# A change to a kernel

A Trainium2 kernel in raw Bass. Each change is traced through the code before it is run; then its result is given, and at the end why.

## The inputs

The reference program's inputs, by name, type and shape:

~~~text
L0_attn_x: float32 [4, 1024, 128]
L0_attn_phazor_init_re: float32 [128]
L0_attn_phazor_init_im: float32 [128]
L0_attn_phazor_angle: float32 [128]
L0_attn_ln_minus_ln_phazor_abs: float32 [128]
L0_attn_last_conv_re: float32 [128]
L0_attn_last_conv_im: float32 [128]
L0_attn_ln_phazor_scale: float32 [128]
L0_ffn_w_gate: float32 [352, 128]
L0_ffn_w_up: float32 [352, 128]
L0_ffn_w_down: float32 [128, 352]
~~~

## The kernel

This version passes the check below. Parts that the changes do not touch are left out, as marked.

~~~python
import math
import concourse.bass as bass
from concourse import mybir
from contextlib import ExitStack
def build(nc, x_in, params_in, w_in, out):
    F32, BF16, I32 = mybir.dt.float32, mybir.dt.bfloat16, mybir.dt.int32
    ALU = mybir.AluOpType
    ACT = mybir.ActivationFunctionType
    X_AXIS = mybir.AxisListType.X
    B, L, D = x_in.shape
    P = 128
    I = w_in.shape[1] - 6 * P
    NCH = 3
    ROWS = [min(P, I - P * c) for c in range(NCH)]
    CUT = [min(P * c, I - P) for c in range(NCH)]
    TWICE = P * (NCH - 1) - CUT[-1]
    BLK = 16
    TG = 4
    PAIR = 2
    GT = TG * P
    HALVES = L // GT
    NG = B * HALVES
    NT = B * L // P
    NP = NT // PAIR
    XB = D // BLK
    HB = I // BLK
    WB = w_in.shape[1] // BLK
    HBP = PAIR * HB
    XBG = TG * XB
    GU = 2 * NCH * P
    FIRST = 4
    TINY = 1e-12
    NUDGE = 1.0 + 2.0 ** -22
    K = 2.0 ** 22
    FLOOR = 1.5 * K
    BEND = 2.0 ** 23 / 12
    BASE = 2.0 ** 24 / 3
    ROUND = 1.5 * 2.0 ** 23
# ... lines 39 to 41 left out
    with ctx:
        def sb(name, shape, dt=F32):
            return ctx.enter_context(nc.sbuf_tensor(name, shape, dt))
        def ps(name, shape):
            return ctx.enter_context(nc.psum_tensor(name, shape, F32))
        def sem(name):
            return ctx.enter_context(nc.semaphore(name))
        x_all = sb("x_all", [P, NT, D])
        par = sb("par", [P, 7])
        w_raw = sb("w_raw", [P, WB * BLK])
        w_q = sb("w_q", [P, WB * BLK])
        w_v = sb("w_v", [P, GU])
        w_sq = sb("w_sq", [P, GU], BF16)
        w_big = sb("w_big", [P, GU], BF16)
        w_amax = sb("w_amax", [P, WB])
        w_scale = sb("w_scale", [P, WB])
        w_inv = sb("w_inv", [P, WB])
# ... lines 59 to 61 left out
        ident = sb("ident", [P, P])
        plus = sb("plus", [P, P], BF16)
        minus = sb("minus", [P, P], BF16)
# ... lines 65 to 111 left out
        ps_u = ps("ps_u", [P, 2 * PAIR, 512])
        ps_g = ps("ps_g", [P, 512])
        ps_x = ps("ps_x", [P, 512])
        ps_h = ps("ps_h", [P, 512])
        ps_o = ps("ps_o", [P, 512])
# ... lines 117 to 122 left out
        s_signs = sem("signed_idents_ready")
# ... lines 124 to 128 left out
        s_dcol = sem("decay_columns_in_psum")
# ... lines 130 to 135 left out
        s_diag = sem("diagonals_ready")
# ... lines 137 to 141 left out
        s_turned = sem("state_turned")
        s_wstep = sem("w_quant_step")
        s_wv = sem("w_over_scale")
        s_wsq = sem("w_squared")
        s_wbig = sem("w_big_ready")
        s_wr = sem("w_rounded")
        s_winv = sem("w_inverses_ready")
        s_wq = sem("gate_up_quantised")
        s_dv = sem("w_down_over_scale")
# ... lines 151 to 160 left out
        s_stats = sem("ln_ready")
        s_xn = sem("xn_tiles_ready")
        s_xam = sem("x_amax_ready")
        s_xrc = sem("first_x_inverses")
# ... lines 165 to 201 left out
        def blocks(ap):
            return ap.rearrange("p (b e) -> p b e", e=BLK)
        def spread(ap):
            return ap.unsqueeze(2).to_broadcast([ap.shape[0], ap.shape[1], BLK])
        def flat(t):
            return t.rearrange("p j n -> p (j n)")
        def col(n):
            return vec[:, n:n + 1]
        def p(n):
            return par[:, n:n + 1]
        theta, decay, gate, neg_gate = col(2), col(10), col(11), col(12)
        first_re, first_im, neg_turn = col(18), col(19), col(20)
        base_c, quarter_c, round_c, unround_c, tiny_c, neg_tiny_c = (consts[:, n:n + 1] for n in range(6))
        X_COLS = slice(HBP, HBP + XBG)
        def in_tiles(t):
            return t[:, :].rearrange("d (p j) -> d j p", j=TG)
        def slot(q):
            return ps_u[:, q % 2 * PAIR:(q % 2 + 1) * PAIR, :]
        def in_slot(q, j0=0, j1=PAIR):
            return slot(q)[:, j0:j1, 0:I]
        def slot_blocks(q, j0=0, j1=PAIR):
            return in_slot(q, j0, j1).rearrange("p j (b e) -> p j b e", e=BLK)
        def maxima(q):
            return slot(q)[:, 0, I:I + HBP + XBG]
        def sums(count):
            return [ps_h[:, k * count:(k + 1) * count] for k in range(5)]
        def decay_row(q, j):
            return slot(q)[:, j, 511:512].to_broadcast([P, GT])
        def pair_scales(t, j0=0, j1=PAIR):
            a = t[:, j0 * HB:j1 * HB].rearrange("p (j b) -> p j b", b=HB).unsqueeze(3)
            return a.to_broadcast([P, j1 - j0, HB, BLK])
        def x_scale(g):
            return den_x[g][:, :] if g < FIRST else den[(2 * g - 5) % 4][:, X_COLS]
        def x_inverse(g):
            return inv_x[g][:, :] if g < FIRST else inv[1][:, X_COLS]
        def with_x(q):
            return q % 2 == 1 and FIRST <= (q + 5) // 2 < NG
        def hq_blocks(q, j0=0, j1=PAIR):
            return hq[q % 3][:, j0:j1, :].rearrange("p j (b e) -> p j b e", e=BLK)
        def hn_blocks(q, j0=0, j1=PAIR):
            return hn[q % 3][:, j0:j1, :].rearrange("p j (b e) -> p j b e", e=BLK)
        def w_bank(n):
            return ps_u[:, n, 0:NCH * D]
        def w_cols(n):
            return slice(n * NCH * D, (n + 1) * NCH * D)
        LAST = NP - 1
        SETTLED = 4
        def n_late(q):
            return min(max(q + 1 - SETTLED, 0), LAST - SETTLED)
        def inverted(q):
            return 2 * (q + 1) - n_late(q)
        def parts(q):
            return ((0, PAIR),) if q < LAST else tuple((j, j + 1) for j in range(PAIR))
        def done(q, n=None):
            return q + 1 if q < LAST else LAST + 1 + (PAIR - 1 if n is None else n)
        def x_parts(g):
            return ((0, GT // 2), (GT // 2, GT)) if g == 0 else ((0, GT),)
        def x_done(g, n=1):
            return g + 1 + n
        @block.sync
        def _(sp):
            for g in range(NG):
                if g == FIRST - 1:
                    sp.dma_start(w_raw[:, :], w_in[:, :]).then_inc(s_w, 16)
                sp.dma_start(x_all[:, g * TG:(g + 1) * TG, :], x_tiles[g]).then_inc(s_x[g], 16)
            for g in range(NG - 1):
# ... lines 268 to 275 left out
        def _(pool):
# ... lines 277 to 288 left out
            def v_step(ins):
                n_v[0] += 1
                ins.then_inc(s_vec, 1)
                pool.wait_ge(s_vec, n_v[0])
            LN2_HI = 0.693145751953125
            LN2_LO = math.log(2.0) - LN2_HI
            def decay_chain():
                pool.wait_ge(s_dexp, 1)
                v_step(pool.tensor_tensor(col(3), col(0), p(V_SC), ALU.mult))
                v_step(pool.tensor_scalar(col(4), col(3), 87.0, -87.0, ALU.min, ALU.max))
                v_step(pool.tensor_scalar(col(5), col(4), 1.0 / math.log(2.0), ROUND, ALU.mult, ALU.add))
                v_step(pool.tensor_scalar(col(6), col(5), 1.0, -ROUND, ALU.mult, ALU.add))
                v_step(pool.tensor_scalar(col(7), col(6), LN2_HI, None, ALU.mult))
                v_step(pool.tensor_tensor(col(7), col(7), col(4), ALU.subtract))
                v_step(pool.tensor_scalar(col(8), col(6), LN2_LO, col(7), ALU.mult, ALU.add))
                v_step(pool.tensor_scalar(expo[:, :], col(6), -(2.0 ** 23), 127 * 2.0 ** 23, ALU.mult, ALU.add))
                v_step(pool.tensor_scalar(col(9), col(8), 1.0 / math.factorial(7), 1.0 / math.factorial(6),
                                          ALU.mult, ALU.add))
                for n in range(5, -1, -1):
                    if n == 4:
                        part_turns()
                    v_step(pool.tensor_scalar(col(9), col(9), col(8), 1.0 / math.factorial(n), ALU.mult, ALU.add))
                v_step(pool.tensor_tensor(decay, col(9), expo[:, :].bitcast(F32), ALU.mult))
                v_step(pool.tensor_scalar(gate, decay, -1.0, 1.0, ALU.mult, ALU.add))
                pool.tensor_scalar(neg_gate, gate, -1.0, None, ALU.mult).then_inc(s_decay, 1)
            def part_turns():
                pool.wait_ge(s_whole, 2)
                pool.tensor_tensor(turns[:, :], turns[:, :], whole[:, :], ALU.subtract).then_inc(s_frac, 1)
            def first_state():
                pool.wait_ge(s_sin, 1)
                pool.wait_ge(s_cos, 1)
                pool.tensor_tensor(col(14), p(V_LASTI), sin_t[:, 1:2], ALU.mult).then_inc(s_init, 1)
                pool.tensor_tensor(col(15), p(V_LASTI), cos_t[:, 1:2], ALU.mult).then_inc(s_init, 1)
                pool.tensor_tensor(col(16), p(V_LASTR), cos_t[:, 1:2], ALU.mult).then_inc(s_init, 1)
                pool.tensor_tensor(col(17), p(V_LASTR), sin_t[:, 1:2], ALU.mult).then_inc(s_init, 1)
                pool.wait_ge(s_init, 4)
                pool.tensor_tensor(first_re, col(16), col(14), ALU.subtract).then_inc(s_init, 1)
                pool.tensor_tensor(first_im, col(17), col(15), ALU.add).then_inc(s_init, 1)
                pool.tensor_scalar(neg_turn, sin_t[:, GT:GT + 1], -1.0, None, ALU.mult).then_inc(s_init, 1)
            def divide_x(g, n, c0, c1):
                if g < FIRST:
                    pool.wait_ge(s_xrc, 2 * g + 2)
                else:
                    pool.wait_ge(s_rc, inverted(2 * g - 5))
                if g >= 3:
                    pool.wait_ge(s_xqT, x_done(g - 3))
                pool.tensor_tensor(blocks(xv[g % 3][:, c0:c1]), blocks(xn[g % 3][:, c0:c1]),
                                   spread(x_inverse(g)[:, c0 // BLK:c1 // BLK]), ALU.mult).then_inc(s_xv, 1)
            def shift_x(g, n, c0, c1):
                pool.wait_ge(s_xbig, x_done(g, n))
                pool.tensor_tensor(xt[g % 2][:, c0:c1], xbig[g % 2][:, c0:c1], xv[g % 3][:, c0:c1],
                                   ALU.subtract).then_inc(s_xt, 1)
            def shift_back_x(g, n, c0, c1):
                pool.wait_ge(s_xt, x_done(g, n))
                pool.tensor_tensor(xt[g % 2][:, c0:c1], xbig[g % 2][:, c0:c1], xt[g % 2][:, c0:c1],
                                   ALU.subtract).then_inc(s_xr, 1)
            def scale_x(g, n, c0, c1):
                pool.wait_ge(s_xr, x_done(g, n))
                pool.tensor_tensor(blocks(xv[g % 3][:, c0:c1]), blocks(xt[g % 2][:, c0:c1]),
                                   spread(x_scale(g)[:, c0 // BLK:c1 // BLK]), ALU.mult).then_inc(s_xq, 1)
            def divide_down():
                pool.wait_ge(s_winv, 1)
                pool.tensor_tensor(blocks(wd_v[:, :]), blocks(w_raw[:, GU:]), spread(w_inv[:, GU // BLK:]),
                                   ALU.mult).then_inc(s_dv, 1)
            def scale_down():
                pool.wait_ge(s_drc, 1)
                pool.tensor_tensor(blocks(w_q[:, GU:]), blocks(wd_r[:, :]), spread(w_scale[:, GU // BLK:]),
                                   ALU.mult).then_inc(s_dq, 1)
# ... lines 357 to 364 left out
            def demodulate_re(g):
                demodulate(g, in_re, u_re, s_ure, s_gre, 1)
            def demodulate_im(g):
                demodulate(g, in_im, u_im, s_uim, s_gim, 2)
# ... lines 369 to 376 left out
            def modulate_re(g):
                modulate(g, out_re, g_re, s_gre, y_re, s_yre, 1)
            def modulate_im(g):
                modulate(g, out_im, g_im, s_gim, y_im, s_yim, 2)
            def scale_h(q):
                pool.wait_ge(s_hn, done(q))
                if q >= 3:
                    pool.wait_ge(s_hT, PAIR * (q - 2))
                pool.tensor_tensor(hq_blocks(q), hn_blocks(q), pair_scales(den[q % 4]),
                                   ALU.mult).then_inc(s_hq, 1)
            decay_chain()
            for n, (c0, c1) in enumerate(x_parts(0)):
                divide_x(0, n, c0, c1)
            for n, (c0, c1) in enumerate(x_parts(0)):
                shift_x(0, n, c0, c1)
                shift_back_x(0, n, c0, c1)
                scale_x(0, n, c0, c1)
            divide_down()
            first_state()
            divide_x(1, 1, 0, GT)
            shift_x(1, 1, 0, GT)
            shift_back_x(1, 1, 0, GT)
            scale_x(1, 1, 0, GT)
            demodulate_re(0)
            demodulate_im(0)
            scale_h(0)
            divide_x(2, 1, 0, GT)
            scale_down()
            demodulate_re(1)
            shift_x(2, 1, 0, GT)
            shift_back_x(2, 1, 0, GT)
            scale_x(2, 1, 0, GT)
            modulate_re(0)
            modulate_im(0)
            pool.wait_ge(s_wTc, 3)
            pool.memset(wd_T[0:TWICE, NCH - 1, :], 0.0).then_inc(s_wcut, 1)
            demodulate_im(1)
            scale_h(1)
# ... lines 415 to 446 left out
        def _(act):
            act.dma_start(par[:, :], params_in[:, :]).then_inc(s_par, 16)
            act.wait_ge(s_ident, 1)
            act.mul(plus[:, :], ident[:, :], 1.0).then_inc(s_signs, 1)
            act.mul(minus[:, :], ident[:, :], -1.0).then_inc(s_signs, 1)
            act.wait_ge(s_par, 16)
            act.activation(col(0), p(V_LND), ACT.Exp).then_inc(s_dexp, 1)
            act.activation(silu[0][:, 0, 0:1], p(V_LND), ACT.Silu)
            TURN = 2 * math.pi * (1 - 2.0 ** -22)
            def whole_turns():
                act.wait_ge(s_const, 6)
                act.wait_ge(s_turns, 1)
                act.activation(whole[:, :], turns[:, :], ACT.Identity, bias=round_c).then_inc(s_whole, 1)
                act.wait_ge(s_whole, 1)
                act.activation(whole[:, :], whole[:, :], ACT.Identity, bias=unround_c).then_inc(s_whole, 1)
            def sine():
                act.wait_ge(s_frac, 1)
                act.activation(sin_t[:, :], turns[:, :], ACT.Sin, scale=TURN).then_inc(s_sin, 1)
                act.activation(fold[:, :], turns[:, :], ACT.Abs).then_inc(s_fold, 1)
            def cosine():
                act.wait_ge(s_fold, 1)
                act.activation(cos_t[:, :], fold[:, :], ACT.Sin, bias=quarter_c, scale=-TURN).then_inc(s_cos, 1)
            def diagonals():
                act.wait_ge(s_ident, 1)
                act.mul(diag[0][:, :], ident[:, :], p(V_CR)).then_inc(s_diag, 1)
                act.mul(diag[1][:, :], ident[:, :], p(V_CI)).then_inc(s_diag, 1)
                act.wait_ge(s_diag, 1)
                act.mul(diag[2][:, :], diag[0][:, :], -1.0).then_inc(s_diag, 1)
            def copy_in_table(n):
                act.wait_ge(s_tab, n + 1)
                act.copy((in_re, in_im)[n][:, :], ps_o[:, :]).then_inc(s_intab, 1)
            def out_tables():
                act.wait_ge(s_decay, 1)
                act.wait_ge(s_sin, 1)
                act.wait_ge(s_cos, 1)
                act.mul(out_re[:, :], cos_t[:, 0:GT], gate).then_inc(s_outtab, 1)
                act.mul(out_im[:, :], sin_t[:, 0:GT], neg_gate).then_inc(s_outtab, 1)
            def turn_state(g):
# ... lines 485 to 494 left out
                act.activation(turned[:, b, 0:1], re, ACT.Identity, scale=cos_c,
                               bias=turned[:, b, 2:3]).then_inc(s_turned, 1)
                act.wait_ge(s_part, 2 * b + 2)
                act.activation(turned[:, b, 1:2], re, ACT.Identity, scale=sin_c,
                               bias=turned[:, b, 3:4]).then_inc(s_turned, 1)
            def decay_columns():
                act.wait_ge(s_decay, 1)
                for q in range(2):
                    for j in range(PAIR):
                        act.copy(slot(q)[:, j, 511:512], decay).then_inc(s_dcol, 1)
            def big_w(n):
                cols = w_cols(n)
                act.wait_ge(s_wv, 1)
                act.activation(w_sq[:, cols], w_v[:, cols], ACT.Square, scale=math.sqrt(BEND)).then_inc(s_wsq, 1)
                act.wait_ge(s_wsq, n + 1)
                act.activation(w_big[:, cols], w_sq[:, cols], ACT.Identity, bias=base_c).then_inc(s_wbig, 1)
            def copy_weight(n):
                src, dst = ((ps_u[:, 3, :], wg_T[:, :]), (ps_h, wu_T[:, :]), (ps_o, flat(wd_T[:, :, :])))[n]
                act.wait_ge(s_wT, n + 1)
                act.copy(dst, src[:, 0:dst.shape[1]]).then_inc(s_wTc, 1)
            def big_down():
                act.wait_ge(s_dv, 1)
                act.activation(wd_sq[:, :], wd_v[:, :], ACT.Square, scale=math.sqrt(BEND)).then_inc(s_dsq, 1)
                act.wait_ge(s_dsq, 1)
                act.activation(wd_big[:, :], wd_sq[:, :], ACT.Identity, bias=base_c).then_inc(s_dbig, 1)
            def copy_rounded_down():
                act.wait_ge(s_dr, 1)
                act.copy(wd_r[:, :], ps_o[:, 0:I]).then_inc(s_drc, 1)
            def normalise(g, j0, j1):
                if g >= 3 and j0 == 0:
                    act.wait_ge(s_xv, x_done(g - 3))
                    act.wait_ge(s_xnT, g - 2)
                    act.wait_ge(s_xam, g - 2)
                for j in range(j0, j1):
                    t = g * TG + j
                    act.activation(xn[g % 3][:, j * D:(j + 1) * D], x_all[:, t, :], ACT.Identity,
                                   scale=rstd[:, t:t + 1], bias=shift[:, t:t + 1]).then_inc(s_xn, 1)
            def big_x(g, n, c0, c1):
                act.wait_ge(s_xv, x_done(g, n))
                if g >= 1:
                    act.wait_ge(s_xbig, x_done(g - 1))
                act.activation(xsq[:, c0:c1], xv[g % 3][:, c0:c1], ACT.Square,
                               scale=math.sqrt(BEND)).then_inc(s_xsq, 1)
                act.wait_ge(s_xsq, x_done(g, n))
                if g >= 2:
                    act.wait_ge(s_xr, x_done(g - 2))
                act.activation(xbig[g % 2][:, c0:c1], xsq[:, c0:c1], ACT.Identity, bias=base_c).then_inc(s_xbig, 1)
            def copy_xnT(g):
                act.wait_ge(s_xnT, g + 1)
                if g >= 2:
                    act.wait_ge(s_ure, g - 1)
                    act.wait_ge(s_uim, g - 1)
                act.copy(in_tiles(xn_T[g % 2]), ps_x[:, :].rearrange("d (j p) -> d j p", j=TG)).then_inc(s_xnTc, 1)
            def copy_xqT(g, n, c0, c1):
                act.wait_ge(s_xqT, x_done(g, n))
                if g >= 2:
                    act.wait_ge(s_up, TG * (g - 1))
                act.copy(xq_T[g % 2][:, c0:c1], ps_x[:, c0:c1]).then_inc(s_xqTc, 1)
            def silu_tile(t):
                q, j = t // PAIR, t % PAIR
                act.wait_ge(s_gate, t + 1)
                if q >= 2 and j == 0:
                    act.wait_ge(s_h, q - 1)
                act.activation(silu[q % 2][:, j, :], ps_g[:, 0:I], ACT.Silu).then_inc(s_silu, 1)
            def copy_hT(t):
                act.wait_ge(s_hT, t + 1)
                if t >= 3:
                    act.wait_ge(s_down, t - 2)
                act.copy(hq_T[t % 3][:, :], ps_h[:, 0:NCH * P]).then_inc(s_hTc, 1)
            def big_h(q, n, j0, j1):
                act.wait_ge(s_hv, done(q, n))
                act.activation(big[q % 2][:, j0:j1, :], in_slot(q, j0, j1), ACT.Abs, scale=K).then_inc(s_big, 1)
            def scales(q):
                n = HBP + (XBG if with_x(q) else 0)
                act.wait_ge(s_ham, q + 1)
                if with_x(q):
                    g = (q + 5) // 2
                    act.wait_ge(s_xam, g + 1)
                    act.wait_ge(s_xq, x_done(g - 2))
                act.activation(above[:, 0:n], maxima(q)[:, 0:n], ACT.Relu, scale=NUDGE / 6,
                               bias=neg_tiny_c).then_inc(s_above, 1)
                act.wait_ge(s_above, n_late(q))
                act.wait_ge(s_hq, q - 3)
                act.activation(den[q % 4][:, 0:n], above[:, 0:n], ACT.Identity, bias=tiny_c).then_inc(s_den, 1)
            def copy_out(g):
                act.wait_ge(s_down, TG * (g + 1))
                act.copy(flat(x_all[:, g * TG:(g + 1) * TG, :]), ps_o[:, :]).then_inc(s_oc, 1)
            (n0, (a0, a1)), (n1, (b0, b1)) = enumerate(x_parts(0))
            whole_turns()
            diagonals()
            sine()
            act.wait_ge(s_stats, 1)
            normalise(0, 0, TG)
            cosine()
            normalise(1, 0, PAIR)
            decay_columns()
            big_x(0, n0, a0, a1)
            big_w(0)
            big_w(1)
            big_x(0, n1, b0, b1)
            copy_weight(0)
            copy_xqT(0, n0, a0, a1)
            copy_weight(1)
            silu_tile(0)
            normalise(1, PAIR, TG)
            silu_tile(1)
            copy_in_table(0)
            copy_xqT(0, n1, b0, b1)
            silu_tile(2)
            big_x(1, 1, 0, GT)
            big_h(0, 0, 0, PAIR)
            copy_in_table(1)
            silu_tile(3)
            copy_xnT(0)
            act.wait_ge(s_stats, 2)
            normalise(2, 0, TG)
            copy_xqT(1, 1, 0, GT)
            big_down()
            silu_tile(4)
            copy_xnT(1)
            silu_tile(5)
            copy_rounded_down()
            out_tables()
            big_h(1, 0, 0, PAIR)
            big_x(2, 1, 0, GT)
            normalise(3, 0, TG)
# ... lines 621 to 683 left out
        def _(pe):
            pe.wait_ge(s_ident, 1)
            def warm(bank, n):
                for _n in range(n):
                    pe.transpose(bank[:, 0:P], ident[:, :], ident[:, :])
            def copy_w():
                pe.wait_ge(s_wv, 1)
                pe.wait_ge(s_dcol, 2 * PAIR)
                for n in range(2):
                    pe.matmul(w_bank(n), ident[:, :], w_v[:, w_cols(n)], start=True, stop=False)
            def round_w(n):
                pe.wait_ge(s_signs, 2)
                pe.wait_ge(s_wbig, n + 1)
                pe.matmul(w_bank(n), plus[:, :], w_big[:, w_cols(n)], start=False, stop=False)
                pe.matmul(w_bank(n), minus[:, :], w_big[:, w_cols(n)], start=False, stop=True).then_inc(s_wr, 1)
            def round_down():
                pe.wait_ge(s_dbig, 1)
                pe.wait_ge(s_intab, 2)
                pe.matmul(ps_o[:, 0:I], ident[:, :], wd_v[:, :], start=True, stop=False)
                pe.matmul(ps_o[:, 0:I], plus[:, :], wd_big[:, :], start=False, stop=False)
                pe.matmul(ps_o[:, 0:I], minus[:, :], wd_big[:, :], start=False, stop=True).then_inc(s_dr, 1)
            def turn_weight(n):
                if n < 2:
                    pe.wait_ge(s_wq, n + 1)
                else:
                    pe.wait_ge(s_dq, 1)
                for c in range(NCH):
                    if n < 2:
                        dst = (ps_u[:, 3, :], ps_h)[n]
                        w = w_q[0:ROWS[c], (n * NCH + c) * D:(n * NCH + c + 1) * D]
                        m = pe.transpose(dst[:, c * P:c * P + ROWS[c]], w, ident[0:ROWS[c], 0:ROWS[c]])
                    else:
                        w = w_q[:, 2 * NCH * D + CUT[c]:2 * NCH * D + CUT[c] + P]
                        m = pe.transpose(ps_o[:, c * P:(c + 1) * P], w, ident[:, :])
                m.then_inc(s_wT, 1)
            def turn_xn(g):
                pe.wait_ge(s_xn, TG * (g + 1))
                pe.wait_ge(s_xqTc, x_done(g))
                for j in range(TG):
                    m = pe.transpose(ps_x[:, j * P:(j + 1) * P], xn[g % 3][:, j * D:(j + 1) * D], ident[:, :])
                m.then_inc(s_xnT, 1)
            def turn_xq(g, n, c0, c1):
                pe.wait_ge(s_xq, x_done(g, n))
                if g > 0:
                    pe.wait_ge(s_xnTc, g)
                for c in range(c0, c1, P):
                    m = pe.transpose(ps_x[:, c:c + P], xv[g % 3][:, c:c + P], ident[:, :])
                m.then_inc(s_xqT, 1)
            def x_cols(t):
                return xq_T[t // TG % 2][:, t % TG * P:(t % TG + 1) * P]
            def gate_tile(t):
                if t == 0:
                    pe.wait_ge(s_wTc, 1)
                    pe.wait_ge(s_xqTc, 1)
                elif t == PAIR:
                    pe.wait_ge(s_xqTc, 2)
                elif t % TG == 0:
                    pe.wait_ge(s_xqTc, x_done(t // TG))
                if t > 0:
                    pe.wait_ge(s_silu, t)
                pe.matmul(ps_g[:, 0:I], x_cols(t), wg_T[:, :], start=True, stop=True).then_inc(s_gate, 1)
            def up_tile(t):
                q, j = t // PAIR, t % PAIR
                if t == 0:
                    pe.wait_ge(s_wTc, 2)
                    pe.wait_ge(s_dcol, 2 * PAIR)
                if q >= 2 and j == 0:
                    pe.wait_ge(s_hn, done(q - 2))
                pe.matmul(slot(q)[:, j, 0:I], x_cols(t), wu_T[:, :], start=True, stop=True).then_inc(s_up, 1)
            def up_pair(q):
                for j in range(PAIR):
                    up_tile(q * PAIR + j)
            def in_table(n):
                (d0, d1) = ((diag[0], diag[1]), (diag[1], diag[2]))[n]
                if n == 0:
                    pe.wait_ge(s_diag, 3)
                    pe.wait_ge(s_sin, 1)
                    pe.wait_ge(s_cos, 1)
                else:
                    pe.wait_ge(s_intab, 1)
                pe.matmul(ps_o[:, :], d0[:, :], cos_t[:, 0:GT], start=True, stop=False)
                pe.matmul(ps_o[:, :], d1[:, :], sin_t[:, 0:GT], start=False, stop=True).then_inc(s_tab, 1)
# ... lines 766 to 788 left out
            def sum_down(t, o):
                pe.wait_ge(s_hTc, t + 1)
                if t == 0:
                    pe.wait_ge(s_wcut, 1)
                for c in range(NCH):
                    m = pe.matmul(o, hq_T[t % 3][:, c * P:(c + 1) * P], wd_T[:, c, :],
                                  start=False, stop=(c == NCH - 1))
                m.then_inc(s_down, 1)
            def out_cols(t):
                return ps_o[:, t % TG * P:(t % TG + 1) * P]
            warm(ps_o, 16)
            pe.wait_ge(s_diag, 3)
            warm(ps_o, 24)
            in_table(0)
            copy_w()
            for n in range(2):
                round_w(n)
            turn_weight(0)
            turn_xq(0, 0, 0, GT // 2)
            turn_weight(1)
            gate_tile(0)
            up_tile(0)
            gate_tile(1)
            up_tile(1)
            turn_xq(0, 1, GT // 2, GT)
            gate_tile(2)
            in_table(1)
            turn_xn(0)
            for q in range(NP):
                a, b = 2 * q - 4, 2 * q - 3
                if q < LAST:
# ... lines 820 to 823 left out
                    turn_xq(q // 2 + 1, 1, 0, GT)
                if q < LAST:
                    up_pair(q + 1)
                if q in (0, 2):
                    turn_xq(q // 2 + 1, 1, 0, GT)
                if q + 1 < LAST and (q < SETTLED or q % 2 == 1):
                    gate_tile(2 * q + 4)
# ... lines 831 to 834 left out
                    sum_down(b, out_cols(b))
                if q % 2 == 0 and q // 2 + 1 < NG:
                    turn_xn(q // 2 + 1)
                if q == 0:
                    round_down()
                if q >= SETTLED and q % 2 == 0 and q + 1 < LAST:
                    gate_tile(2 * q + 4)
                if q >= 1:
# ... lines 843 to 853 left out
            pe.wait_ge(s_xnTc, NG)
            pe.wait_ge(s_silu, NT)
            for n in range(PAIR):
                sum_parts(NT - 2 + n, ends[n])
# ... lines 858 to 863 left out
        def _(dve):
            def theta_step(n):
                dve.wait_ge(s_par, 16)
                if n == 0:
                    dve.tensor_tensor(col(1), p(V_ANG), p(V_SC), ALU.mult).then_inc(s_theta, 1)
                else:
                    dve.wait_ge(s_theta, 1)
                    dve.tensor_scalar(theta, col(1), 1.0 / (2 * math.pi), None, ALU.mult).then_inc(s_theta, 1)
            def moments(t0, t1):
                for t in range(t0, t1):
                    if t % TG == 0:
                        dve.wait_ge(s_x[t // TG], 16)
                    dve.bn_stats(bn[:, t, :], x_all[:, t, :]).then_inc(s_bn, 1)
            n_ln = [0]
            def stats_view(n):
                g0, g1 = ((0, 2), (2, NG))[n]
                return (slice(g0 * TG, g1 * TG), *sums((g1 - g0) * TG))
            def variance(n):
                ts, means, rests, gaps, var, part = stats_view(n)
                dve.wait_ge(s_bn, (2 * TG, NT)[n])
                if n == 1:
                    dve.wait_ge(s_wTc, 2)
                n0 = n_ln[0]
                dve.tensor_reduce(means, bn[:, ts, 1:5:3], X_AXIS, ALU.add).then_inc(s_ln, 1)
                dve.tensor_reduce(rests, bn[:, ts, 2:6:3], X_AXIS, ALU.add).then_inc(s_ln, 1)
                dve.wait_ge(s_ln, n0 + 1)
                for dst in (gaps, apart[:, ts]):
                    dve.scalar_tensor_tensor(dst, means, 0.5, bn[:, ts, 1], ALU.mult, ALU.subtract).then_inc(s_ln, 1)
                dve.wait_ge(s_ln, n0 + 2)
                dve.tensor_scalar(within[:, ts], rests, 1.0 / D, 1e-5, ALU.mult, ALU.add).then_inc(s_ln, 1)
                dve.wait_ge(s_ln, n0 + 5)
                dve.tensor_tensor(gaps, gaps, apart[:, ts], ALU.mult).then_inc(s_ln, 1)
                dve.wait_ge(s_ln, n0 + 6)
                dve.tensor_tensor(var, gaps, within[:, ts], ALU.add).then_inc(s_ln, 1)
                n_ln[0] += 7
            def guess(n):
                ts, means, rests, gaps, var, part = stats_view(n)
                dve.wait_ge(s_ln, n_ln[0])
                dve.tensor_scalar(rstd[:, ts].bitcast(I32), var.bitcast(I32), -0.5, float(0x5f3759df),
                                  ALU.mult, ALU.add).then_inc(s_ln, 1)
                n_ln[0] += 1
            def root(n, k):
                ts, means, rests, gaps, var, part = stats_view(n)
                dve.wait_ge(s_ln, n_ln[0])
                if k == 0:
                    dve.tensor_tensor(part, var, rstd[:, ts], ALU.mult).then_inc(s_ln, 1)
                elif k == 1:
                    dve.scalar_tensor_tensor(part, part, -0.5, rstd[:, ts], ALU.mult, ALU.mult).then_inc(s_ln, 1)
                else:
                    dve.scalar_tensor_tensor(rstd[:, ts], part, 1.5, rstd[:, ts], ALU.add,
                                             ALU.mult).then_inc(s_ln, 1)
                n_ln[0] += 1
            def offset(n):
                ts, means, rests, gaps, var, part = stats_view(n)
                dve.wait_ge(s_ln, n_ln[0])
                dve.scalar_tensor_tensor(shift[:, ts], means, -0.5, rstd[:, ts], ALU.mult,
                                         ALU.mult).then_inc(s_stats, 1)
            def scale_of_w():
                dve.wait_ge(s_w, 16)
                dve.tensor_reduce(w_amax[:, :], blocks(w_raw[:, :]), X_AXIS, ALU.max,
                                  apply_absolute_value=True).then_inc(s_wstep, 1)
                dve.wait_ge(s_wstep, 1)
                dve.tensor_scalar(w_inv[:, :], w_amax[:, :], NUDGE / 6, TINY, ALU.mult, ALU.max).then_inc(s_wstep, 1)
                dve.tensor_scalar(w_scale[:, :], w_amax[:, :], 1.0 / 6 / NUDGE, TINY / NUDGE, ALU.mult,
                                  ALU.max).then_inc(s_wstep, 1)
                dve.wait_ge(s_wstep, 2)
                dve.reciprocal(w_inv[:, :], w_inv[:, :]).then_inc(s_winv, 1)
            def divide_w():
                dve.wait_ge(s_winv, 1)
                dve.tensor_tensor(blocks(w_v[:, :]), blocks(w_raw[:, 0:GU]), spread(w_inv[:, 0:GU // BLK]),
                                  ALU.mult).then_inc(s_wv, 1)
            def scale_w(n):
                dve.wait_ge(s_wr, n + 1)
                dve.tensor_tensor(blocks(w_q[:, w_cols(n)]), blocks(w_bank(n)),
                                  spread(w_scale[:, n * NCH * XB:(n + 1) * NCH * XB]), ALU.mult).then_inc(s_wq, 1)
            def x_amax(g, dst):
                dve.wait_ge(s_xn, TG * (g + 1))
                dve.tensor_reduce(dst, blocks(xn[g % 3][:, :]), X_AXIS, ALU.max,
                                  apply_absolute_value=True).then_inc(s_xam, 1)
            def place_of_x(g):
                return ps_h[:, 512 - XBG:512] if g < 2 else maxima(g - 1)[:, X_COLS]
            def first_x_amax(g):
                x_amax(g, place_of_x(g))
            def first_x_scale(g):
                dve.wait_ge(s_xam, g + 1)
                dve.tensor_scalar(den_x[g][:, :], place_of_x(g), NUDGE / 6, TINY * NUDGE, ALU.mult,
                                  ALU.max).then_inc(s_xrc, 1)
            def first_x_inverse(g):
                dve.wait_ge(s_xrc, 2 * g + 1)
                dve.reciprocal(inv_x[g][:, :], den_x[g][:, :]).then_inc(s_xrc, 1)
            def scale_of_first_x(g):
                first_x_amax(g)
                first_x_scale(g)
                first_x_inverse(g)
            def product(q):
                dve.wait_ge(s_silu, PAIR * (q + 1))
                dve.wait_ge(s_up, PAIR * (q + 1))
                dve.tensor_tensor(in_slot(q), silu[q % 2][:, :, :], in_slot(q), ALU.mult).then_inc(s_h, 1)
            def amax_h(q):
                dve.wait_ge(s_h, q + 1)
                dve.tensor_reduce(maxima(q)[:, 0:HBP].rearrange("p (j b) -> p j b", b=HB), slot_blocks(q),
                                  X_AXIS, ALU.max, apply_absolute_value=True).then_inc(s_ham, 1)
            def scales(q, x):
                scale_only(q, x)
                inverse_only(q, x)
            def scale_only(q, x):
                n = HBP + (XBG if x else 0)
                dve.wait_ge(s_ham, q + 1)
                if x:
                    g = (q + 5) // 2
                    dve.wait_ge(s_xam, g + 1)
                    dve.wait_ge(s_xv, x_done(g - 1))
                    dve.wait_ge(s_xq, x_done(g - 2))
                dve.tensor_scalar(den[q % 4][:, 0:n], maxima(q)[:, 0:n], NUDGE / 6, TINY * NUDGE, ALU.mult,
                                  ALU.max).then_inc(s_rc, 1)
            def inverse_only(q, x):
                n = HBP + (XBG if x else 0)
                dve.wait_ge(s_rc, inverted(q) - 1)
                dve.reciprocal(inv[q % 2][:, 0:n], den[q % 4][:, 0:n]).then_inc(s_rc, 1)
            def inverses(q, x):
                n = HBP + (XBG if x else 0)
                dve.wait_ge(s_den, n_late(q))
                if x:
                    dve.wait_ge(s_xv, x_done((q + 5) // 2 - 1))
                dve.reciprocal(inv[q % 2][:, 0:n], den[q % 4][:, 0:n]).then_inc(s_rc, 1)
            def divide_h(q):
                dve.wait_ge(s_rc, inverted(q))
                for j0, j1 in parts(q):
                    dve.tensor_tensor(slot_blocks(q, j0, j1), slot_blocks(q, j0, j1),
                                      pair_scales(inv[q % 2], j0, j1), ALU.mult).then_inc(s_hv, 1)
            def shift_h(q, n, j0, j1):
                dve.wait_ge(s_big, done(q, n))
                dve.scalar_tensor_tensor(in_slot(q, j0, j1), big[q % 2][:, j0:j1, :], FLOOR, in_slot(q, j0, j1),
                                         ALU.max, ALU.subtract).then_inc(s_ht, 1)
            def shift_back_h(q, n, j0, j1):
                dve.wait_ge(s_ht, done(q, n))
                if q >= 3:
                    dve.wait_ge(s_hq, q - 2)
                dve.scalar_tensor_tensor(hn[q % 3][:, j0:j1, :], big[q % 2][:, j0:j1, :], FLOOR, in_slot(q, j0, j1),
                                         ALU.max, ALU.subtract).then_inc(s_hn, 1)
            def scan(g, q, n, state, u, ready, scanned, made, first):
# ... lines 1005 to 1015 left out
                dve.tensor_tensor_scan(state[g % 2][:, :], row, u[g % 2][:, :], init,
                                       ALU.mult, ALU.add).then_inc(scanned, 1)
            def scan_re(g, q):
                scan(g, q, 0, g_re, u_re, s_ure, s_gre, s_yre, first_re)
            def scan_im(g, q):
                scan(g, q, 1, g_im, u_im, s_uim, s_gim, s_yim, first_im)
            theta_step(0)
# ... lines 1023 to 1028 left out
            moments(8, 9)
            root(0, 1)
            root(0, 2)
            root(0, 0)
            moments(9, 10)
            root(0, 1)
            root(0, 2)
            root(0, 0)
            moments(10, 11)
            root(0, 1)
            root(0, 2)
            moments(11, 12)
            offset(0)
            scale_of_w()
            scale_of_first_x(0)
            divide_w()
            moments(12, 22)
            scale_w(0)
            moments(22, 24)
            scale_w(1)
            moments(24, NT)
            variance(1)
            guess(1)
            first_x_amax(1)
            root(1, 0)
            first_x_scale(1)
            root(1, 1)
            first_x_inverse(1)
            root(1, 2)
            product(0)
            root(1, 0)
            amax_h(0)
            root(1, 1)
            scale_only(0, False)
            root(1, 2)
            inverse_only(0, False)
            root(1, 0)
            divide_h(0)
            root(1, 1)
            root(1, 2)
            offset(1)
            for q in range(1, SETTLED):
                g = q // 2
                shift_h(q - 1, 0, 0, PAIR)
                shift_back_h(q - 1, 0, 0, PAIR)
                product(q)
                amax_h(q)
                if q in (1, 2):
                    scale_of_first_x(q + 1)
                if with_x(q):
                    x_amax((q + 5) // 2, maxima(q)[:, X_COLS])
                scales(q, with_x(q))
                divide_h(q)
                if q == 1 or q == 2:
                    scan_re(g, q)
                if q % 2 == 1:
                    scan_im(g, q)
            for q in range(SETTLED, NP):
                g = q // 2
# ... lines 1088 to 1110 left out
def kernel(L0_attn_x, L0_attn_phazor_init_re, L0_attn_phazor_init_im, L0_attn_phazor_angle,
# ... lines 1112 to 1120 left out
        L0_attn_ln_phazor_scale)], axis=1))
    def chunks(w):
        rows, d = w.shape
        n = -(-rows // 128)
        padded = np.zeros((n * 128, d), w.dtype)
        padded[:rows] = w
        return padded.reshape(n, 128, d).transpose(1, 0, 2).reshape(128, n * d)
# ... lines 1128 to 1132 left out
    aps = [nc.dram_tensor(name, a.shape, F32, kind="ExternalInput").ap() for name, a in ins.items()]
    o = nc.dram_tensor("out", x.shape, F32, kind="ExternalOutput").ap()
# ... lines 1135 to 1138 left out
~~~

## The check

Each version is built for the chip and then run in the instruction-level simulator with its race detector on. The run must end, and the outputs must be finite and agree with the reference within bounds. A version can fail by a data race, a semaphore race, a deadlock, NaN or inf, wrong values, a read of memory that it has not written, or a refusal by the build. The simulator fills memory that was never written with NaN and refuses most reads of bytes that still belong to an earlier tile. The race detector takes semaphore waits and drains, with what follows from them, as order. Queue order serves between TensorE's matmuls and transposes, except in the row-tile case below; on another engine it does not order a compute instruction's write after an earlier compute instruction's read, whatever the distance. It also counts as data races, when nothing orders them, two engines on one PSUM bank and 32-partition quadrant, reads included; two matmuls from different row tiles of one tiling mode into one bank and quadrant; and two Pool instructions in which different Q7 cores both read or both write the same 16 partitions, the cores being counted from each operand's start partition. A wait on an engine's compute instruction covers its earlier compute instructions. Most reads of SBUF or PSUM bytes last written under another tensor's name are refused, padding included.

## Change 1, to the kernel above

~~~diff
--- before.py
+++ after.py
@@ -50,8 +50,6 @@
         par = sb("par", [P, 7])
         w_raw = sb("w_raw", [P, WB * BLK])
         w_q = sb("w_q", [P, WB * BLK])
-        w_v = sb("w_v", [P, GU])
-        w_sq = sb("w_sq", [P, GU], BF16)
         w_big = sb("w_big", [P, GU], BF16)
         w_amax = sb("w_amax", [P, WB])
         w_scale = sb("w_scale", [P, WB])
@@ -142,9 +140,7 @@
         s_turned = sem("state_turned")
         s_wstep = sem("w_quant_step")
         s_wv = sem("w_over_scale")
-        s_wsq = sem("w_squared")
-        s_wbig = sem("w_big_ready")
-        s_wr = sem("w_rounded")
+        s_wabs = sem("w_abs_ready")
         s_winv = sem("w_inverses_ready")
         s_wq = sem("gate_up_quantised")
         s_dv = sem("w_down_over_scale")
@@ -240,10 +236,7 @@
             return hq[q % 3][:, j0:j1, :].rearrange("p j (b e) -> p j b e", e=BLK)
         def hn_blocks(q, j0=0, j1=PAIR):
             return hn[q % 3][:, j0:j1, :].rearrange("p j (b e) -> p j b e", e=BLK)
-        def w_bank(n):
-            return ps_u[:, n, 0:NCH * D]
-        def w_cols(n):
-            return slice(n * NCH * D, (n + 1) * NCH * D)
+        w_v = flat(ps_u[:, :, :])[:, 0:GU]
         LAST = NP - 1
         SETTLED = 4
         def n_late(q):
@@ -305,7 +298,7 @@
                 v_step(pool.tensor_scalar(col(9), col(8), 1.0 / math.factorial(7), 1.0 / math.factorial(6),
                                           ALU.mult, ALU.add))
                 for n in range(5, -1, -1):
-                    if n == 4:
+                    if n == 3:
                         part_turns()
                     v_step(pool.tensor_scalar(col(9), col(9), col(8), 1.0 / math.factorial(n), ALU.mult, ALU.add))
                 v_step(pool.tensor_tensor(decay, col(9), expo[:, :].bitcast(F32), ALU.mult))
@@ -313,6 +306,7 @@
                 pool.tensor_scalar(neg_gate, gate, -1.0, None, ALU.mult).then_inc(s_decay, 1)
             def part_turns():
                 pool.wait_ge(s_whole, 2)
+                pool.wait_ge(s_stats, 1)
                 pool.tensor_tensor(turns[:, :], turns[:, :], whole[:, :], ALU.subtract).then_inc(s_frac, 1)
             def first_state():
                 pool.wait_ge(s_sin, 1)
@@ -387,13 +381,13 @@
             decay_chain()
             for n, (c0, c1) in enumerate(x_parts(0)):
                 divide_x(0, n, c0, c1)
+            divide_down()
             for n, (c0, c1) in enumerate(x_parts(0)):
                 shift_x(0, n, c0, c1)
                 shift_back_x(0, n, c0, c1)
                 scale_x(0, n, c0, c1)
-            divide_down()
+            divide_x(1, 1, 0, GT)
             first_state()
-            divide_x(1, 1, 0, GT)
             shift_x(1, 1, 0, GT)
             shift_back_x(1, 1, 0, GT)
             scale_x(1, 1, 0, GT)
@@ -401,8 +395,8 @@
             demodulate_im(0)
             scale_h(0)
             divide_x(2, 1, 0, GT)
+            demodulate_re(1)
             scale_down()
-            demodulate_re(1)
             shift_x(2, 1, 0, GT)
             shift_back_x(2, 1, 0, GT)
             scale_x(2, 1, 0, GT)
@@ -459,11 +453,10 @@
                 act.activation(whole[:, :], turns[:, :], ACT.Identity, bias=round_c).then_inc(s_whole, 1)
                 act.wait_ge(s_whole, 1)
                 act.activation(whole[:, :], whole[:, :], ACT.Identity, bias=unround_c).then_inc(s_whole, 1)
-            def sine():
+            def sine_and_cosine():
                 act.wait_ge(s_frac, 1)
                 act.activation(sin_t[:, :], turns[:, :], ACT.Sin, scale=TURN).then_inc(s_sin, 1)
                 act.activation(fold[:, :], turns[:, :], ACT.Abs).then_inc(s_fold, 1)
-            def cosine():
                 act.wait_ge(s_fold, 1)
                 act.activation(cos_t[:, :], fold[:, :], ACT.Sin, bias=quarter_c, scale=-TURN).then_inc(s_cos, 1)
             def diagonals():
@@ -499,15 +492,14 @@
                                bias=turned[:, b, 3:4]).then_inc(s_turned, 1)
             def decay_columns():
                 act.wait_ge(s_decay, 1)
+                act.wait_ge(s_wq, 1)
+                act.wait_ge(s_xrc, 4)
                 for q in range(2):
                     for j in range(PAIR):
                         act.copy(slot(q)[:, j, 511:512], decay).then_inc(s_dcol, 1)
-            def big_w(n):
-                cols = w_cols(n)
+            def abs_w():
                 act.wait_ge(s_wv, 1)
-                act.activation(w_sq[:, cols], w_v[:, cols], ACT.Square, scale=math.sqrt(BEND)).then_inc(s_wsq, 1)
-                act.wait_ge(s_wsq, n + 1)
-                act.activation(w_big[:, cols], w_sq[:, cols], ACT.Identity, bias=base_c).then_inc(s_wbig, 1)
+                act.activation(w_big[:, :], w_v, ACT.Abs, scale=K).then_inc(s_wabs, 1)
             def copy_weight(n):
                 src, dst = ((ps_u[:, 3, :], wg_T[:, :]), (ps_h, wu_T[:, :]), (ps_o, flat(wd_T[:, :, :])))[n]
                 act.wait_ge(s_wT, n + 1)
@@ -579,42 +571,39 @@
             def copy_out(g):
                 act.wait_ge(s_down, TG * (g + 1))
                 act.copy(flat(x_all[:, g * TG:(g + 1) * TG, :]), ps_o[:, :]).then_inc(s_oc, 1)
-            (n0, (a0, a1)), (n1, (b0, b1)) = enumerate(x_parts(0))
             whole_turns()
             diagonals()
-            sine()
             act.wait_ge(s_stats, 1)
             normalise(0, 0, TG)
-            cosine()
+            sine_and_cosine()
             normalise(1, 0, PAIR)
+            abs_w()
+            for n, (c0, c1) in enumerate(x_parts(0)):
+                big_x(0, n, c0, c1)
+            normalise(1, PAIR, TG)
+            copy_in_table(0)
+            copy_weight(0)
+            copy_xqT(0, 0, 0, GT // 2)
+            copy_weight(1)
             decay_columns()
-            big_x(0, n0, a0, a1)
-            big_w(0)
-            big_w(1)
-            big_x(0, n1, b0, b1)
-            copy_weight(0)
-            copy_xqT(0, n0, a0, a1)
-            copy_weight(1)
             silu_tile(0)
-            normalise(1, PAIR, TG)
             silu_tile(1)
-            copy_in_table(0)
-            copy_xqT(0, n1, b0, b1)
+            copy_xqT(0, 1, GT // 2, GT)
+            big_x(1, 1, 0, GT)
             silu_tile(2)
-            big_x(1, 1, 0, GT)
+            copy_xnT(0)
+            copy_in_table(1)
             big_h(0, 0, 0, PAIR)
-            copy_in_table(1)
             silu_tile(3)
-            copy_xnT(0)
+            big_down()
+            copy_xqT(1, 1, 0, GT)
             act.wait_ge(s_stats, 2)
             normalise(2, 0, TG)
-            copy_xqT(1, 1, 0, GT)
-            big_down()
             silu_tile(4)
+            silu_tile(5)
             copy_xnT(1)
-            silu_tile(5)
+            out_tables()
             copy_rounded_down()
-            out_tables()
             big_h(1, 0, 0, PAIR)
             big_x(2, 1, 0, GT)
             normalise(3, 0, TG)
@@ -686,16 +675,6 @@
             def warm(bank, n):
                 for _n in range(n):
                     pe.transpose(bank[:, 0:P], ident[:, :], ident[:, :])
-            def copy_w():
-                pe.wait_ge(s_wv, 1)
-                pe.wait_ge(s_dcol, 2 * PAIR)
-                for n in range(2):
-                    pe.matmul(w_bank(n), ident[:, :], w_v[:, w_cols(n)], start=True, stop=False)
-            def round_w(n):
-                pe.wait_ge(s_signs, 2)
-                pe.wait_ge(s_wbig, n + 1)
-                pe.matmul(w_bank(n), plus[:, :], w_big[:, w_cols(n)], start=False, stop=False)
-                pe.matmul(w_bank(n), minus[:, :], w_big[:, w_cols(n)], start=False, stop=True).then_inc(s_wr, 1)
             def round_down():
                 pe.wait_ge(s_dbig, 1)
                 pe.wait_ge(s_intab, 2)
@@ -704,7 +683,7 @@
                 pe.matmul(ps_o[:, 0:I], minus[:, :], wd_big[:, :], start=False, stop=True).then_inc(s_dr, 1)
             def turn_weight(n):
                 if n < 2:
-                    pe.wait_ge(s_wq, n + 1)
+                    pe.wait_ge(s_wq, 1)
                 else:
                     pe.wait_ge(s_dq, 1)
                 for c in range(NCH):
@@ -797,23 +776,18 @@
             def out_cols(t):
                 return ps_o[:, t % TG * P:(t % TG + 1) * P]
             warm(ps_o, 16)
-            pe.wait_ge(s_diag, 3)
-            warm(ps_o, 24)
             in_table(0)
-            copy_w()
-            for n in range(2):
-                round_w(n)
             turn_weight(0)
             turn_xq(0, 0, 0, GT // 2)
             turn_weight(1)
             gate_tile(0)
             up_tile(0)
             gate_tile(1)
+            turn_xq(0, 1, GT // 2, GT)
             up_tile(1)
-            turn_xq(0, 1, GT // 2, GT)
             gate_tile(2)
+            turn_xn(0)
             in_table(1)
-            turn_xn(0)
             for q in range(NP):
                 a, b = 2 * q - 4, 2 * q - 3
                 if q < LAST:
@@ -824,6 +798,8 @@
                     turn_xq(q // 2 + 1, 1, 0, GT)
                 if q < LAST:
                     up_pair(q + 1)
+                if q == 1:
+                    round_down()
                 if q in (0, 2):
                     turn_xq(q // 2 + 1, 1, 0, GT)
                 if q + 1 < LAST and (q < SETTLED or q % 2 == 1):
@@ -835,8 +811,6 @@
                     sum_down(b, out_cols(b))
                 if q % 2 == 0 and q // 2 + 1 < NG:
                     turn_xn(q // 2 + 1)
-                if q == 0:
-                    round_down()
                 if q >= SETTLED and q % 2 == 0 and q + 1 < LAST:
                     gate_tile(2 * q + 4)
                 if q >= 1:
@@ -930,18 +904,22 @@
                 dve.reciprocal(w_inv[:, :], w_inv[:, :]).then_inc(s_winv, 1)
             def divide_w():
                 dve.wait_ge(s_winv, 1)
-                dve.tensor_tensor(blocks(w_v[:, :]), blocks(w_raw[:, 0:GU]), spread(w_inv[:, 0:GU // BLK]),
+                dve.tensor_tensor(blocks(w_v), blocks(w_raw[:, 0:GU]), spread(w_inv[:, 0:GU // BLK]),
                                   ALU.mult).then_inc(s_wv, 1)
-            def scale_w(n):
-                dve.wait_ge(s_wr, n + 1)
-                dve.tensor_tensor(blocks(w_q[:, w_cols(n)]), blocks(w_bank(n)),
-                                  spread(w_scale[:, n * NCH * XB:(n + 1) * NCH * XB]), ALU.mult).then_inc(s_wq, 1)
+            def round_w():
+                dve.wait_ge(s_wabs, 1)
+                dve.scalar_tensor_tensor(w_v, w_big[:, :], FLOOR, w_v, ALU.max, ALU.subtract).then_inc(s_wstep, 1)
+                dve.wait_ge(s_wstep, 4)
+                dve.scalar_tensor_tensor(w_v, w_big[:, :], FLOOR, w_v, ALU.max, ALU.subtract).then_inc(s_wstep, 1)
+                dve.wait_ge(s_wstep, 5)
+                dve.tensor_tensor(blocks(w_q[:, 0:GU]), blocks(w_v), spread(w_scale[:, 0:GU // BLK]),
+                                  ALU.mult).then_inc(s_wq, 1)
             def x_amax(g, dst):
                 dve.wait_ge(s_xn, TG * (g + 1))
                 dve.tensor_reduce(dst, blocks(xn[g % 3][:, :]), X_AXIS, ALU.max,
                                   apply_absolute_value=True).then_inc(s_xam, 1)
             def place_of_x(g):
-                return ps_h[:, 512 - XBG:512] if g < 2 else maxima(g - 1)[:, X_COLS]
+                return maxima(max(g - 1, 1))[:, X_COLS]
             def first_x_amax(g):
                 x_amax(g, place_of_x(g))
             def first_x_scale(g):
@@ -1029,59 +1007,64 @@
             moments(8, 9)
             root(0, 1)
             root(0, 2)
+            moments(9, 10)
             root(0, 0)
-            moments(9, 10)
+            root(0, 1)
+            moments(10, 11)
+            root(0, 2)
+            root(0, 0)
+            moments(11, 12)
             root(0, 1)
             root(0, 2)
-            root(0, 0)
-            moments(10, 11)
-            root(0, 1)
-            root(0, 2)
-            moments(11, 12)
             offset(0)
             scale_of_w()
             scale_of_first_x(0)
             divide_w()
-            moments(12, 22)
-            scale_w(0)
-            moments(22, 24)
-            scale_w(1)
-            moments(24, NT)
+            moments(12, 16)
+            round_w()
+            scale_of_first_x(1)
+            moments(16, NT)
             variance(1)
+            product(0)
             guess(1)
-            first_x_amax(1)
+            amax_h(0)
             root(1, 0)
-            first_x_scale(1)
+            scale_only(0, False)
             root(1, 1)
-            first_x_inverse(1)
+            inverse_only(0, False)
             root(1, 2)
-            product(0)
+            divide_h(0)
             root(1, 0)
-            amax_h(0)
-            root(1, 1)
-            scale_only(0, False)
-            root(1, 2)
-            inverse_only(0, False)
-            root(1, 0)
-            divide_h(0)
             root(1, 1)
             root(1, 2)
+            root(1, 0)
+            shift_h(0, 0, 0, PAIR)
+            root(1, 1)
+            shift_back_h(0, 0, 0, PAIR)
+            root(1, 2)
+            product(1)
             offset(1)
-            for q in range(1, SETTLED):
+            amax_h(1)
+            scale_of_first_x(2)
+            scales(1, False)
+            divide_h(1)
+            scan_re(0, 1)
+            scan_im(0, 1)
+            for q in range(2, SETTLED):
                 g = q // 2
                 shift_h(q - 1, 0, 0, PAIR)
                 shift_back_h(q - 1, 0, 0, PAIR)
                 product(q)
                 amax_h(q)
-                if q in (1, 2):
-                    scale_of_first_x(q + 1)
+                if q == 2:
+                    scale_of_first_x(3)
                 if with_x(q):
                     x_amax((q + 5) // 2, maxima(q)[:, X_COLS])
                 scales(q, with_x(q))
                 divide_h(q)
-                if q == 1 or q == 2:
+                if q % 2 == 0:
                     scan_re(g, q)
-                if q % 2 == 1:
+                else:
                     scan_im(g, q)
             for q in range(SETTLED, NP):
                 g = q // 2
~~~

### Trace

1. Hunks in order.
   - SBUF `w_v` and `w_sq` go.
   - Semaphores `s_wsq`, `s_wbig` and `s_wr` go; `s_wabs` comes.
   - `w_v` becomes `flat(ps_u[:, :, :])[:, 0:GU]`: 768 fp32, all of PSUM bank 0 and half of bank 1.
   - `part_turns` moves from n == 4 to n == 3 and gains `s_stats` 1.
   - Pool: `divide_down`, `first_state` and `scale_down` change places.
   - ACT: sine and cosine are merged; `decay_columns` gains waits on `s_wq` 1 and `s_xrc` 4; `abs_w` replaces `big_w`; the prologue is reordered.
   - PE: `copy_w`, `round_w`, 24 warm transposes and an early `s_diag` wait go; `turn_weight` waits `s_wq` 1; `round_down` moves to q == 1; small swaps.
   - DVE: `round_w` replaces `scale_w`; `place_of_x` is `maxima(max(g - 1, 1))`; the prologue is reordered, with q = 1 unrolled.

2. Operand legality. `scalar_tensor_tensor(w_v, w_big[:, :], FLOOR, w_v, ALU.max, ALU.subtract)` has one PSUM tensor input, `w_v`, and one SBUF bf16 input. The Trainium skill's PSUM page allows VectorE at most one PSUM tensor input and 4-byte writes; the output is fp32. The final product reads `w_v` in PSUM and `w_scale` in SBUF. `abs_w` reads PSUM and writes SBUF. No Pool or TensorE operand names `w_v`. Legal.

3. Semaphore counts in `round_w`. `scale_of_w` raises `s_wstep` to 1, 2 and 3. The first subtraction makes it 4 and is awaited; the second makes it 5 and is awaited. The `w_scale` write is increment 3, covered by the wait for 5. The first in-place write follows `s_wabs` 1, so ACT's read of `w_v` is finished.

4. Are the values right? `w_big` = bf16(|v|·2^22), floored at 1.5·2^22. With v = 1.2 the magic is 1.5·2^22, fp32 spacing 0.5, giving 1.0. With v = 2.3 it lies above 2^23, spacing 1, giving 2. With v = 5.2 it is above 2^24, spacing 2, giving 6. With v = 2.0001 bf16 gives 2^23, the difference falls in the lower binade, and 2 results. M − (M − v) keeps the sign. A zero block gives FLOOR − FLOOR = 0. This is the formula `shift_h`/`shift_back_h` use. FP4 rounding holds.

5. Does `w_v` overlap the decay column of bank 0? Column 511 lies inside 0:768. `decay_columns` waits `s_wq` 1, the last reader of `w_v`, so the column is written afterwards. `up_tile(0)` waits `s_dcol` 4 before PE touches bank 0 or 1. PE's `turn_weight(0)` uses bank 3 after `s_wq` 1, and ACT's `copy_weight(0)` precedes `decay_columns` on ACT after `s_wT` 1. No bank overlap.

6. New place of x maxima. g = 0, 1, 2 all use `maxima(1)`, bank 2, at I + HBP. For g = 1, the overwrite follows `first_x_inverse(0)`, which waited `s_xrc` 1, so the scale's read is done. For g = 2, `s_xrc` 3 was awaited by `first_x_inverse(1)`. ACT's write to bank 2 column 511 waits `s_xrc` 4, and PE's `up_tile(2)` follows `s_dcol` 4. At g = 2 the next PE write to bank 2 is `up_tile(6)` after `s_hn` 2, and ACT's `big_h(1)` awaits `s_hv` 2. All ordered.

7. Waits lost with the removed PE blocks: `s_wv`, `s_dcol`, `s_signs` 2, `s_wbig`. Who orders `plus` and `minus` before `round_down`? It waits `s_dbig` 1, an ACT increment issued after both `act.mul` writes; a wait on an engine's compute instruction covers its earlier compute instructions. `in_table(0)` keeps `s_diag` 3. `turn_weight(1)` writes `ps_h` after `s_wq` 1, later on DVE than `offset(0)`, the last group-0 use of `ps_h`.

8. Newton steps. Group 0 keeps the sequence 1,2,0,1,2,0,1,2. Group 1 runs 0,1,2 three times, as before, each awaiting `n_ln`. `variance(1)` waits `s_wTc` 2, after ACT's copy out of `ps_h`.

9. Formerly `offset(1)` preceded `shift_back_h(0)`, so `s_hn` 1 proved the statistics had left `ps_h`. Now `root(1, 2)`, `product(1)` and `offset(1)` come after it. Can PE transpose h into `ps_h` meanwhile? `turn_h` is left out. The printed loop reaches `if q >= 1:` after `gate_tile(6)` at q = 1, which waits `s_silu` 6. `silu_tile(4)` and `silu_tile(5)` come after `act.wait_ge(s_stats, 2)` on ACT, so that wait proves `offset(1)` done. If `turn_h` stands there, the order holds through ACT; its place is not printed.

10. Deadlock, prologue. ACT `normalise(0)` needs `s_stats` 1 from DVE; Pool `part_turns` needs the same, then releases sine. `abs_w` needs `divide_w`, which follows `scale_of_first_x(0)` (`s_xn` 4). `round_w` needs `s_wabs`; `scale_of_first_x(1)` needs `s_xn` 8, whose `normalise(1, PAIR, TG)` stands after `big_x(0)`, which needs `s_xv` 1 and 2 from Pool on `s_xrc` 2. `copy_in_table(0)` needs PE's `in_table(0)`. `copy_weight(0)` needs `s_wq`. `copy_xqT(0, 0)` needs Pool's first scaled half on `s_xbig` 1. `decay_columns` needs `s_xrc` 4. No cycle.

11. Deadlock, next. PE `gate_tile(1)` needs silu 1; `turn_xq(0, 1)` needs `s_xq` 2, and `gate_tile(0)` already awaited `s_xqTc` 1, so `ps_x` is free. `gate_tile(2)` needs silu 2 and `s_xqTc` 2; ACT does both before `silu_tile(2)`. ACT's `big_x(1)` needs `s_xv` 3 on `s_xrc` 4. `copy_xnT(0)` and `copy_in_table(1)` match PE's `turn_xn(0)`, `in_table(1)`. `big_h(0)` needs `divide_h(0)`, which needs silu 2 and up 2. `product(1)` needs silu 4 and up 4, both before ACT's wait for `s_stats` 2; the printed part shows `up_pair(1)` at q = 0, while the call of `gate_tile(3)` is left out.

12. `round_down` at q = 1 follows `up_pair(2)`, needing `s_hn` 1, produced by DVE after `s_big` 1. ACT's `silu_tile(5)` and `copy_xnT(1)` stand before `copy_rounded_down`; `turn_xn(1)` is at q = 0. Pool's `scale_down` needs `s_drc` 1, and `demodulate_re(1)` before it presumably consumes `copy_xnT(1)`; its waits are partly unprinted. The PE call of `turn_weight(2)` is unprinted too; nothing printed puts it before the new `round_down`. `divide_x(2)` needs `s_xrc` 6, and `normalise(2)` feeds it after `s_stats` 2, with `offset(1)` earlier on DVE. It closes.

13. Later loop. q = 2 runs `scan_re(1)`, q = 3 `scan_im(1)`, q = 1 both for g = 0: same as before. `scale_of_first_x(3)` stays at q = 2, with `maxima(2)`. `with_x(1)` is False, since 3 < FIRST, so `scales(1, False)` agrees.

14. Weighing. No printed line gives a fault. The riskiest new access is DVE's late use of `ps_h` in `offset(1)`, closed by `act.wait_ge(s_stats, 2)` feeding `s_silu`, which PE awaits in `gate_tile`. The bank 0 decay column is closed by `act.wait_ge(s_wq, 1)`. The remaining doubt lies in the unprinted PE loop lines. The forecast is a pass.

Verdict before the run: it passes the check (chance of passing: 82 in 100).

### Result

The version passed the check. It also gave the right result on a Trainium2 chip.

## Why change 1 passed

A near version failed with a data race:

~~~text
PsumBankConflict: PSUM bank conflict (core 0): PE WRITE(ps_h) and the earlier DVE WRITE(ps_h) both use PSUM bank 6, partitions 0-31, and nothing orders them: the earlier instruction is DVE instruction #48 and engine PE is only synchronized with DVE instructions through #47.
Prior Instruction I-1630 : DVE TensorReduce wait:S[xn_tiles_ready]>=8 out=[dt.float32@ps_h_set+480:[[512, 128], [1, 32]]] in=[dt.float32@xn1_set:[[512, 128], [16, 32], [1, 16]]] op=AluOpType.max axis=AxisListType.X apply_absolute_value=True  update:S[x_amax_ready]++1
[cut]
~~~

From that version to this one:

~~~diff
--- before.py
+++ after.py
@@ -920,5 +920,5 @@
                                   apply_absolute_value=True).then_inc(s_xam, 1)
             def place_of_x(g):
-                return ps_h[:, 512 - XBG:512] if g < 2 else maxima(g - 1)[:, X_COLS]
+                return maxima(max(g - 1, 1))[:, X_COLS]
             def first_x_amax(g):
                 x_amax(g, place_of_x(g))
~~~

In the changed order `scale_of_first_x(1)` runs on DVE straight after `round_w()`. The last instruction of `round_w` raises `s_wq`, and `turn_weight(1)` on PE transposes into `ps_h` once `pe.wait_ge(s_wq, 1)` passes. That wait covers DVE only through that instruction, so the maxima reduce after it is unordered with PE.

The near version kept `ps_h[:, 512 - XBG:512]` for g < 2. Its message names a DVE reduce into `ps_h` from 480, 32 wide, waiting `xn_tiles_ready` >= 8: this is `first_x_amax(1)`. It is DVE #48, while PE is synchronized only through #47, likely the product that raises `s_wq`. The PE write is likely a transpose of `turn_weight(1)`; its instruction is cut. Disjoint columns do not help: the message and the Trainium skill's PSUM page both count by bank and quadrant.

Here `maxima(max(g - 1, 1))[:, X_COLS]` puts the maxima in `ps_u` bank 2. `decay_columns` holds `act.wait_ge(s_xrc, 4)`, reached after `first_x_inverse(1)`, and `up_tile(0)` waits `s_dcol` for 4 before any up product. So both ACT's column 511 and PE's later writes to bank 2 follow the maxima's last read.

In the earlier passing kernel `first_x_amax(1)` stood after `variance(1)`, whose `dve.wait_ge(s_wTc, 2)` put it behind `turn_weight(1)` and its copy.

The trace in hindsight. The forecast was right. Step 6 decided it: it followed the maxima into bank 2 and closed ACT and PE with `s_xrc` 4 and `s_dcol` 4. Step 7 rightly called `offset(0)` the last group-0 use of `ps_h`, but never said that the g = 1 maxima would have raced there. Step 14 ranked `offset(1)` above this access. 

Step 9 rested on the unprinted place of the h transposes, step 12 on unprinted waits in `demodulate` ("presumably") and the unprinted call of `turn_weight(2)`, and step 11 on the unprinted call of `gate_tile(3)`. The clean run settles these doubts for the simulator: no race in `ps_h` and no deadlock. The correct chip result is a separate observation.

To carry over. When a producer's work is moved behind the instruction that raises a semaphore, check whether the consumer of that semaphore writes the same PSUM bank and quadrant, whatever the columns, and find a later wait that covers the moved work.
